# A change to a kernel

A Trainium2 kernel in raw Bass. Each change is traced through the code before it is run; then its result is given, and at the end why.

## The inputs

The reference program's inputs, by name, type and shape:

~~~text
L0_attn_x: float32 [1, 4096, 256]
L0_attn_W_in: float32 [4384, 256]
L0_attn_b_in: float32 [4384]
L0_attn_conv_w: float32 [2304, 4]
L0_attn_dt_bias: float32 [32]
L0_attn_A_log: float32 [32]
L0_attn_D: float32 [32]
L0_attn_norm_w: float32 [2048]
L0_attn_W_out: float32 [256, 2048]
L0_attn_b_out: float32 [256]
L0_ffn_w_gate: float32 [16, 256]
L0_ffn_w1_e: float32 [16, 128, 256]
L0_ffn_w3_e: float32 [16, 128, 256]
L0_ffn_w2_e: float32 [16, 256, 128]
L0_ffn_w1_s: float32 [256, 256]
L0_ffn_w3_s: float32 [256, 256]
L0_ffn_w2_s: float32 [256, 256]
L1_attn_Wq: float32 [256, 256]
L1_attn_gq: float32 [256]
L1_attn_bq: float32 [256]
L1_attn_Wk: float32 [256, 256]
L1_attn_gk: float32 [256]
L1_attn_bk: float32 [256]
L1_attn_Wv: float32 [256, 256]
L1_attn_gv: float32 [256]
L1_attn_bv: float32 [256]
L1_attn_Wp: float32 [256, 256]
L1_attn_bp: float32 [256]
L1_ffn_Wg: float32 [8, 256]
L1_ffn_W1: float32 [8, 512, 256]
L1_ffn_W2: float32 [8, 512, 256]
L1_ffn_W3: float32 [8, 256, 512]
~~~

## The kernel

This version passes the check below. Parts that the changes do not touch are left out, as marked.

~~~python
import numpy as np
import concourse.bass as bass
from concourse import mybir
from contextlib import ExitStack
F32 = mybir.dt.float32
I32 = mybir.dt.int32
ALU = mybir.AluOpType
ACT = mybir.ActivationFunctionType
AX = mybir.AxisListType
ds = bass.ds
P = 128
S, D = 4096, 256
T = S // P
KD = D // P
LN_EPS = 1e-5
BIG = 4
GT = BIG * P
NG = T // BIG
H, HP, N = 32, 64, 128
INTER = H * HP
CH = INTER // P
CC = CH + 2
TAPS = 4
TB = 2
BLK = TB * P
NB = S // BLK
NQ = 4
HQ = H // NQ
CQ = CH // NQ
GW = HQ * HP
STEPS = TB * NQ
VB = 4
VW = P // VB
FAR = -1.0e30
SSD_EPS = 1e-5
# ... lines 36 to 41 stand in the diff
SM0 = E0 + H
N_LOADS = 7
HD = 16
BN_EPS = 1e-5
V_TH, SHARP = 1.0, 4.0
class Step:
# ... lines 48 to 53 left out
    def slot(self, ring):
        return self.n % ring
# ... lines 56 to 60 left out
def reached(eng, sem, step, ring=0, per=1):
# ... lines 62 to 64 left out
def landed(eng, sems, step, ring=0):
    at = step.back(ring)
    if at.n >= 0:
        eng.wait_ge(sems[at.slot(len(sems))], at.rounds(len(sems)) * 16 + 16)
class Chain:
    def __init__(self, eng, sem):
        self.eng, self.sem, self.count = eng, sem, 0
# ... lines 72 to 75 left out
def bcast(ap, n):
    return ap.unsqueeze(2).to_broadcast([ap.shape[0], ap.shape[1], n])
def middle(ap, n):
    return ap.unsqueeze(1).to_broadcast([ap.shape[0], n, ap.shape[1]])
def tokens(dram, t, n=1):
    return dram.rearrange("(t p) d -> p t d", p=P)[:, ds(t, n), :]
class Semaphores:
    def __init__(self, nc, lasting):
        self.nc, self.lasting, self.ctx, self.numbers = nc, lasting, ExitStack(), []
# ... lines 85 to 90 left out
    def __exit__(self, *_):
        with self.nc.Block() as block:
            @block.sync
            def _(sp):
                at = sorted(self.numbers)
                while at:
                    n = 1
                    while n < len(at) and at[n] == at[0] + n:
                        n += 1
                    sp.sem_clear(range(at[0], at[0] + n))
                    at = at[n:]
        self.ctx.close()
def constants(nc, top, sem):
    sb = lambda n, s, d=F32: top.enter_context(nc.sbuf_tensor(n, s, d))
# ... lines 105 to 107 left out
        "before": sb("before", [P, P]),
# ... lines 109 to 111 left out
    with nc.Block() as block:
        @block.gpsimd
        def _(pool):
            nc.gpsimd.memset(k["ident"][:], 0.0).then_inc(zeroed, 1)
            nc.gpsimd.memset(k["upto"][:], 1.0).then_inc(zeroed, 1)
            nc.gpsimd.memset(k["before"][:], 1.0).then_inc(zeroed, 1)
            nc.gpsimd.memset(k["ones"][:], 1.0).then_inc(zeroed, 1)
            pool.wait_ge(zeroed, 4)
            for name, op, fill in (("ident", ALU.not_equal, 1.0), ("upto", ALU.is_ge, 0.0),
                                   ("before", ALU.is_gt, 0.0)):
                nc.gpsimd.affine_select(out=k[name][:], in_=k[name][:], compare_op=op, fill=fill, base=0,
# ... lines 123 to 129 stand in the diff
    with ctx:
        known = stats is not None
        stats = stats if known else sb("stats", [P, T, 6])
# ... lines 133 to 139 left out
        s_xn, s_row = sem(tag + "xn_done"), [sem(f"{tag}rows_stored{n}") for n in range(4)]
        s_t, s_tc, s_p, s_pc, s_q, s_qc = (sem(tag + n) for n in (
            "transposed", "xnT_kept", "projected", "proj_kept", "proj_turned", "small_kept"))
        with nc.Block() as block:
            @block.sync
            def _(sp):
                if x_dram is not None:
                    for n in range(4):
                        sp.dma_start(xs[:, n * 8:n * 8 + 8, :], tokens(x_dram, n * 8, 8)).then_inc(s_x[n], 16)
                for load in loads:
                    load(sp)
                def step(s):
                    g = s.back(1)
                    if g.inside(NG):
                        reached(sp, s_xn, g)
                        sp.dma_start(tokens(rows, g.n * BIG, BIG), xn[:, g.slot(4)]).then_inc(s_row[g.slot(4)], 16)
                pipeline(NG, 1, step)
                for r in range(4):
                    sp.wait_ge(s_row[r], NG // 4 * 16)
            @block.vector
            def _(dve):
                if not known:
                    for n in range(4):
                        dve.wait_ge(s_x[n], 16)
                        for i in range(n * T // 16, (n + 1) * T // 16):
                            for u in range(4):
                                one = lambda a: a[:, ds(i * 4 + u, 1), :].rearrange("p a s -> p (a s)")
                                nc.vector.bn_stats(one(stats), one(xs)).then_inc(s_stats, 1)
# ... lines 168 to 179 left out
                def step(s):
                    if s.inside(NG):
                        reached(dve, s_t, s, 4)
                        landed(dve, s_row, s, 4)
                        for u in range(BIG):
                            t = s.n * BIG + u
                            one = lambda a: a[:, ds(t, 1)]
                            ins = nc.vector.tensor_scalar(xn[:, s.slot(4), u, :],
                                                          xs[:, ds(t, 1), :].rearrange("p a d -> p (a d)"),
# ... lines 189 to 191 left out
                    if q.inside(NG):
                        reached(dve, s_q, q)
                        nc.vector.tensor_copy(small[:, ds(q.n * BIG, BIG), :],
                                              q_ps[:].rearrange("p (t c) -> p t c", t=BIG)[:, :, 0:ns]).then_inc(s_qc, 1)
                pipeline(NG, 3, step)
# ... lines 197 to 202 stand in the diff
                    if g.inside(NG):
                        reached(act, s_t, g)
                        for c in range(KD):
                            ins = nc.scalar.activation(xnT[:, c, ds(g.n * GT, GT)], t_ps[g.slot(2)][c][:], ACT.Copy)
                        ins.then_inc(s_tc, 1)
                    p = s.back(2)
                    if p.inside(NG):
                        reached(act, s_q, p, 2)
                        reached(act, s_p, p)
                        nc.scalar.activation(proj[:, p.slot(2), :], p_ps[:], ACT.Copy).then_inc(s_pc, 1)
                pipeline(NG, 3, step)
            @block.tensor
            def _(pe):
                def step(s):
# ... lines 217 to 225 left out
                    if p.inside(NG):
                        reached(pe, s_pc, p, 1)
                        reached(pe, s_tc, p)
                        for c in range(KD):
                            ins = nc.tensor.matmul(p_ps[:], w_small[:, c, :], xnT[:, c, ds(p.n * GT, GT)],
# ... lines 231 to 233 left out
                    if q.inside(NG):
                        reached(pe, s_qc, q, 1)
                        reached(pe, s_pc, q)
                        for u in range(BIG):
                            ins = nc.tensor.transpose(q_ps[:, u * P:(u + 1) * P],
# ... lines 239 to 245 stand in the diff
    with ctx:
        sc, masked, sel, wgt, rank, pos, tmp = (sb(n, [P, T, e_n]) for n in (
            "sc", "masked", "sel", "wgt", "rank", "pos", "rtmp"))
        cmp = sb("cmp", [P, T, e_n, e_n])
        gs, grank, pair, gcmp = (sb(n, [P, T, GR0]) for n in ("gs", "grank", "pair", "gsel")) if groups else (None,) * 4
        gpc = sb("gcmp", [P, T, GR0, GR0]) if groups else None
        row = sb("row", [P, T])
        onesT = k["ones"][:, 0:T]
        incl = sb("incl", [P, T, e_n])
        cnt, ntf, endt, base = (sb(n, [P, e_n]) for n in ("cnt", "ntf", "endt", "base"))
        nti = sb("nti", [P, e_n], I32)
# ... lines 257 to 267 stand in the diff
        s_cz = sem(tag + "comparisons_zeroed")
        s_iota, s_pad, s_zero, s_zeroed = (sem(tag + n) for n in ("iotas", "pads", "filled", "table_filled"))
        W = T * e_n
        with nc.Block() as block:
            @block.scalar
            def _(act):
                if groups:
                    nc.scalar.activation(sc[:], small[:, :, 0:e_n], ACT.Sigmoid).then_inc(s_sc, 1)
                else:
                    nc.scalar.activation(sc[:], small[:, :, 0:e_n], ACT.Copy).then_inc(s_sc, 1)
                    act.wait_ge(s_e, 1)
                    nc.scalar.activation(wgt[:], tmp[:], ACT.Exp).then_inc(s_ex, 1)
                if extra:
                    extra["scalar"](act)
            @block.tensor
            def _(pe):
                pe.wait_ge(s_sel, 1)
                nc.tensor.matmul(within[:, 0:W], k["before"][:], sel[:].rearrange("p t e -> p (t e)"),
                                 start=True, stop=True)
                nc.tensor.matmul(totals[:, 0:W], k["ones"][:], sel[:].rearrange("p t e -> p (t e)"),
                                 start=True, stop=True).then_inc(s_pre, 1)
                if extra:
                    extra["tensor"](pe)
            @block.gpsimd
            def _(pool):
                for buf in (gpc, cmp) if groups else (cmp,):
                    nc.gpsimd.memset(buf[:], 0.0).then_inc(s_cz, 1)
# ... lines 295 to 311 stand in the diff
            def _(dve):
                link = Chain(dve, s_ch)
                v = nc.vector
                def ranks(dst, src, n, buf):
                    for e in range(n):
                        one = src[:, :, e:e + 1]
                        if e + 1 < n:
                            ins = v.tensor_tensor(buf[:, :, e + 1:, e], one.to_broadcast([P, T, n - 1 - e]), src[:, :, e + 1:], ALU.is_ge)
# ... lines 320 to 367 left out
                link(v.tensor_tensor_scan(endt[:], k["ones"][:, 0:e_n], ntf[:], 0.0, ALU.mult, ALU.add))
                link(v.tensor_tensor(base[:], endt[:], ntf[:], ALU.subtract))
                link(v.tensor_tensor(pos[:], incl[:], tot, ALU.subtract))
                link(v.tensor_tensor(pos[:], pos[:], within[:, 0:W].rearrange("p (t e) -> p t e", e=e_n), ALU.add))
                link(v.scalar_tensor_tensor(pos[:], middle(base[:], T), float(P), pos[:], ALU.mult, ALU.add))
                for q in range(k_n):
                    link(v.scalar_tensor_tensor(tmp[:], rank[:], float(q), pos[:], ALU.is_equal, ALU.mult))
                    link(v.tensor_reduce(posf[:, :, q], tmp[:], AX.X, ALU.add))
                    link(v.scalar_tensor_tensor(tmp[:], rank[:], float(q), wgt[:], ALU.is_equal, ALU.mult))
# ... lines 377 to 385 stand in the diff
                link(v.tensor_scalar(etab[:], ef[:], float(e_n - 1), None, ALU.min))
                if extra:
                    extra["vector"](dve)
def scatter_slots(pool, posi, pay, table, tiles, k_n, s_scat):
    for t in tiles:
        for q in range(k_n):
            pool.indirect_dma_start(table, bass.IndirectOffsetOnAxis(posi[:, t, q:q + 1], 0),
                                    pay[:, t, q, :], None).then_inc(s_scat, 16)
def decay_work(nc, ctx, sem, k, small, bias_dt, a_log, dt, tabs, acum_dram, eacum_dram, w_out, norm_col, s_weights, big):
    sb = lambda n, s, d=F32: ctx.enter_context(nc.sbuf_tensor(n, s, d))
    ps = lambda n: ctx.enter_context(nc.psum_tensor(n, [P, GT], F32))
# ... lines 397 to 411 left out
        link = Chain(pool, s_ch)
# ... lines 413 to 424 left out
        link = Chain(dve, s_rec)
# ... lines 426 to 440 left out
        link = Chain(dve, s_ch2)
# ... lines 442 to 449 left out
    def scalar(act):
# ... lines 451 to 463 left out
        nc.scalar.activation(tabs[:, :, 1:3, :].rearrange("p t a h -> p t (a h)"),
                             tabs[:, :, 1:3, :].rearrange("p t a h -> p t (a h)"), ACT.Exp).then_inc(s_exp, 1)
# ... lines 466 to 477 left out
    def sync(sp):
# ... lines 479 to 481 left out
        for b in range(1, VB):
            sp.dma_start(acum_dram.rearrange("t q b h l -> (t q) b h l")[:, b, :, 0:b * VW],
                         far[:, :, 0:b * VW].to_broadcast([P, HQ, b * VW])).then_inc(s_st, 16)
# ... lines 485 to 495 left out
class Events:
    def __init__(self, sem, per, base=0):
        self.sem, self.per, self.base = sem, per, base
    def wait(self, eng, i, n):
        value = i * self.per + n + self.base
# ... lines 501 to 503 left out
def slots(body):
    for n in range(NB * NQ + DEPTH):
        def at(lag):
            i, q = divmod(n - lag, NQ)
# ... lines 508 to 514 stand in the diff
    PW = BLK + OLD
    with ctx:
        cv = sb("cv", [P, 6, BLK])
# ... lines 518 to 527 left out
        y1 = sb("y1", [P, GW])
        hdd = sb("hdd", [P, 2, GW])
        state = sb("state", [P, INTER])
        sq = sb("sq", [P, 2, CQ, P])
        sqacc = sb("sqacc", [P, TB, CQ, P])
# ... lines 533 to 538 stand in the diff
        ev = lambda name, per, base=0: Events(sem("m_" + name), per, base)
        conv_of = lambda c: c + 2 if c < CH else c - CH
        chunk_of = lambda n: n - 2 if n >= 2 else CH + n
# ... lines 542 to 550 left out
        squared, summed = ev("squared", STEPS), ev("squares_summed", STEPS - TB)
        outd, mok = ev("out_done", STEPS), ev("mo_kept", 1)
        ss_done, ss_kept = ev("ss_done", 1), ev("ss_kept", 1)
# ... lines 554 to 560 stand in the diff
            first = [0, 1] if q == 0 else []
            own = [conv_of(q * CQ + c) for c in range(CQ)]
            soon = first + own[:2]
            return soon + [None] * (4 - len(soon)), own[2:]
# ... lines 565 to 574 stand in the diff
                        src = acum_dram[ds(i * TB + t, 1), q].rearrange("a b h l -> (a b) (h l)")
                        sp.dma_start(ar[:, s % 4].rearrange("p h l -> p (h l)"),
                                     src.unsqueeze(1).to_broadcast([VB, VW, HQ * P])).then_inc(s_ar[s % 4], 16)
# ... lines 578 to 584 left out
                slots(body)
                sp.wait_ge(s_mo, NB * 16 + 16)
# ... lines 587 to 592 stand in the diff
                    s = q * TB + t
                    pool.wait_ge(s_er[t], (i * NQ + q) * 16 + 16)
                    c_copied.wait(pool, i, 1)
                    g.tensor_tensor(er[:, t], er[:, t], middle(cT[:, t * P:(t + 1) * P], HQ), ALU.mult).then_inc(scaled.sem, 1)
                def weigh(i, q, t):
# ... lines 598 to 601 left out
                    g.tensor_tensor(hdd[:, s % 2].rearrange("p (h c) -> p h c", c=HP),
                                    hdt[:, q % 2, t].rearrange("p (h c) -> p h c", c=HP),
                                    bcast(tb[:, t, 0, q * HQ:(q + 1) * HQ], HP), ALU.mult).then_inc(hddd.sem, 1)
                def age(i, q, t):
# ... lines 606 to 609 left out
                    g.tensor_tensor(sv, sv, bcast(tb[:, t, 1, q * HQ:(q + 1) * HQ], HP), ALU.mult).then_inc(aged.sem, 1)
# ... lines 611 to 617 left out
                def body(w, u, v):
                    if w:
# ... lines 620 to 627 stand in the diff
                        scale(i, q, 0)
                        weigh(i, q, 0)
# ... lines 630 to 633 left out
                        add_squares(*v, 1)
                    if u:
# ... lines 636 to 642 stand in the diff
                act.wait_ge(s_bias, 1)
                def first_tap(i, n):
# ... lines 645 to 647 left out
                    a(cv[:, n % 6, :], hp[n % 2][:, OLD:PW], ACT.Identity, bias=bsum[:, c:c + 1],
                      scale=conv[:, c, OLD:TAPS]).then_inc(heva.sem, 1)
# ... lines 650 to 658 left out
                def gate(i, q, c):
# ... lines 660 to 663 left out
                    a(gT[:, q % 2 * CQ + c, :], gp[:, 0:BLK], ACT.Silu, bias=bias[:, cc:cc + 1]).then_inc(gkept.sem, 1)
# ... lines 665 to 674 left out
                def exps(i, q, t):
# ... lines 676 to 678 left out
                    for h in range(HQ):
                        row = ar[:, s % 4, h, :]
                        ins = a(row, row, ACT.Exp, bias=ta[:, t, q * HQ + h:q * HQ + h + 1])
                    ins.then_inc(exped.sem, 1)
                def body(w, u, v):
# ... lines 684 to 701 left out
                    if v and v[1] == NQ - 1:
# ... lines 703 to 705 left out
                        a(mo[:].rearrange("p t d -> p (t d)"), out_ps[:], ACT.Copy).then_inc(mok.sem, 1)
# ... lines 707 to 714 left out
            def _(dve):
# ... lines 716 to 814 left out
            def _(pe):
# ... lines 816 to 830 left out
                def turn(i, n):
                    turn_kept.wait(pe, i, n)
                    silued.wait(pe, i, n // 2 + 1 if n >= 2 else 1)
                    for t in range(TB):
                        rows = slice(t * P, (t + 1) * P)
# ... lines 836 to 919 left out
def expert_loads(wup, up, wdn, down, nu, nd):
    def load(q, e, s):
# ... lines 922 to 942 stand in the diff
        d_ps = [ps("d0"), ps("d1")] if UB == 1 else [ps("d0")] * 2
        RD = 2 if UB == 1 else 1
# ... lines 945 to 957 stand in the diff
                    if n:
                        sp.wait_ge(s_w, 32 * n)
                    load(sp, n, s_w)
                    if n == 0:
                        for t in range(U, nt, U):
                            sp.dma_start(tab[:, t:t + U, :], entries[:, t:t + U, :]).then_inc(s_rest, 16)
                sp.wait_ge(s_w, 32 * e_n)
            @block.gpsimd
            def _(pool):
                def gather(n):
                    if n in (0, U):
                        pool.wait_ge(s_tab if n == 0 else s_rest, 16 if n == 0 else (nt // U - 1) * 16)
                    if n >= XR:
                        pool.wait_ge(s_xt, n - XR + 1)
                        pool.wait_ge(s_xg[n % XR], n // XR * 16)
                    pool.indirect_dma_start(xg[:, n % XR, :], None, rows,
# ... lines 974 to 988 stand in the diff
                    a = s.back(1)
                    if a.inside(nt):
                        reached(act, s_up, a)
                        reached(act, s_hid, a, 2)
                        nc.scalar.activation(sil[:, a.slot(2), :], u_ps[a.slot(2)][0][:, 0:f], ACT.Silu).then_inc(s_sil, 1)
                    b = s.back(2)
                    if b.inside(nt):
                        reached(act, s_ht, b)
                        reached(act, s_dn, b, 2)
                        nc.scalar.activation(hidT[:, b.slot(2), :], h_ps[:, 0:f], ACT.Copy).then_inc(s_hk, 1)
                pipeline(nt, 3, step)
            @block.vector
            def _(dve):
                v = nc.vector
                def step(s):
                    if s.inside(nt):
                        reached(dve, s_xt, s)
                        reached(dve, s_up, s, 2)
                        v.tensor_copy(xgT[:, s.slot(2)].rearrange("p c t -> p (c t)"), x_ps[:, 0:D]).then_inc(s_xk, 1)
                    a = s.back(1)
                    if a.inside(nt):
                        reached(dve, s_sil, a)
# ... lines 1011 to 1023 stand in the diff
                held = {}
                def expert(s):
                    if s.n not in held:
                        held[s.n] = pe.value_load(etab[0:1, ds(s.n, 1)], min_val=0, max_val=e_n - 1)
                    return held[s.n]
                def step(s):
                    if s.inside(nt):
# ... lines 1031 to 1036 left out
                    if a.inside(nt):
                        e = expert(a)
                        pe.wait_ge(s_w, e * 32 + 32)
# ... lines 1040 to 1065 left out
def join_phase(nc, sem, xs, x_dram, mo_dram, ss, b_out, xnT, w13s, w2s, y_dram, stats):
    ctx = ExitStack()
    sb = lambda n, s, d=F32: ctx.enter_context(nc.sbuf_tensor("j_" + n, s, d))
    ps = lambda n: ctx.enter_context(nc.psum_tensor("j_" + n, [P, GT], F32))
    FSC = FS // P
    by_token = y_dram[0:S * K0, :].rearrange("(s k) d -> s (k d)", k=K0)
    with ctx:
# ... lines 1073 to 1077 left out
        d_ps = [ps(f"d{n}") for n in range(BIG)]
# ... lines 1079 to 1083 left out
        with nc.Block() as block:
            @block.sync
            def _(sp):
                def step(s):
                    if s.inside(T):
                        r = s.slot(BIG)
                        sp.wait_ge(s_dk, s.n + 1)
                        sp.dma_start(xr[:, r:r + 1, :], tokens(x_dram, s.n)).then_inc(s_in[r], 16)
                        sp.dma_start(mr[:, r:r + 1, :], tokens(mo_dram, s.n)).then_inc(s_in[r], 16)
                        sp.dma_start(yg[:, r:r + 1].rearrange("p t k d -> p t (k d)"),
                                     tokens(by_token, s.n)).then_inc(s_yg[r], 16)
                pipeline(T, 0, step)
            @block.gpsimd
            def _(pool):
                pool.sem_inc(s_ys, 2)
                for g in range(0, NG):
                    for u in range(BIG):
                        b, t = part[:, u % 2, :], g * BIG + u
                        pool.wait_ge(s_dk, t + BIG - 1)
                        pool.wait_ge(s_yg[u], g * 16 + 16)
                        nc.gpsimd.tensor_tensor(b, yg[:, u, 0, :], yg[:, u, 1, :], ALU.add).then_inc(s_pc, 1)
                        pool.wait_ge(s_pc, t * 2 + 1)
                        nc.gpsimd.tensor_tensor(b, b, yg[:, u, 2, :], ALU.add).then_inc(s_pc, 1)
                        pool.wait_ge(s_pc, t * 2 + 2)
                        nc.gpsimd.tensor_tensor(b, b, yg[:, u, 3, :], ALU.add).then_inc(s_ys, 1)
            @block.scalar
            def _(act):
                act.wait_ge(s_v, 1)
                nc.scalar.activation(rs[:], ss[:], ACT.Sqrt).then_inc(s_std, 1)
                for g in range(0, NG):
                    for c in range(FSC):
                        act.wait_ge(s_up, g * FSC + c + 1)
                        act.wait_ge(s_hs, g * FSC + 1)
                        nc.scalar.activation(sil[:, c, :], h1[c][:], ACT.Silu).then_inc(s_sil, 1)
            @block.vector
            def _(dve):
# ... lines 1120 to 1155 left out
            def _(pe):
# ... lines 1157 to 1181 left out
def attn_phase(nc, sem, k, xs, xnT, w_qkv, w_p, bn_g, bn_b, bp, s_weights, n_weights, posi, pay, table):
    ctx = ExitStack()
    sb = lambda n, s, d=F32: ctx.enter_context(nc.sbuf_tensor("a_" + n, s, d))
    R = 3 * KD
    SCALE = HD ** -0.5
    with ctx:
        raw = sb("raw", [P, R, S])
        stats = sb("stats", [P, R, NG, 6])
# ... lines 1190 to 1194 left out
        s_scat = sem.lasting("a_scattered")
# ... lines 1196 to 1202 left out
        with nc.Block() as block:
            @block.gpsimd
            def _(pool):
                nc.gpsimd.memset(mask[:], 1.0).then_inc(s_m, 1)
                m3 = mask[:].rearrange("p (h d) -> p h d", d=HD)
                for n, (op, base, sign) in enumerate(((ALU.is_ge, 0, 1), (ALU.is_ge, HD - 1, -1))):
                    pool.wait_ge(s_m, n + 1)
                    nc.gpsimd.affine_select(out=m3, in_=m3, compare_op=op, fill=0.0, base=base,
                                            pattern=[[-sign * HD, P // HD], [0, HD]], channel_multiplier=sign).then_inc(s_m, 1)
                pool.wait_ge(s_weights, 16 * n_weights)
                nc.gpsimd.tensor_tensor(xs[:], xs[:], middle(bp[:], T), ALU.add).then_inc(s_bp, 1)
                scatter_slots(pool, posi, pay, table, range(T), K1, s_scat)
                pool.wait_ge(s_scat, T * K1 * 16)
            @block.tensor
            def _(pe):
# ... lines 1218 to 1264 left out
            def _(act):
# ... lines 1266 to 1274 left out
                def v_step(s):
                    if s.inside(NG):
                        reached(act, s_vt, s, 2)
                        for c in range(KD):
                            r = 2 * KD + c
                            ins = nc.scalar.activation(vs[:, s.slot(2), c, :], raw[:, r, ds(s.n * GT, GT)], ACT.Sigmoid,
                                                       bias=a_b[:, r:r + 1], scale=a_s[:, r:r + 1])
# ... lines 1282 to 1285 left out
                def o_step(s):
                    if s.inside(NG):
                        reached(act, s_o, s, 2)
                        reached(act, s_qk, s, 2)
                        for c in range(KD):
                            for dst, r in ((qk, c), (kk, KD + c)):
                                ins = nc.scalar.activation(dst[:, s.slot(2), c, :], raw[:, r, ds(s.n * GT, GT)], ACT.Sigmoid,
                                                           bias=a_b[:, r:r + 1], scale=a_s[:, r:r + 1])
# ... lines 1294 to 1296 left out
            def _(dve):
# ... lines 1298 to 1344 left out
                def o_step(s):
                    if s.inside(NG):
                        reached(dve, s_q, s)
                        v.tensor_tensor(qk[:, s.slot(2)], qk[:, s.slot(2)], kk[:, s.slot(2)], ALU.mult).then_inc(s_qk, 1)
# ... lines 1349 to 1357 left out
def last_phase(nc, sem, xs, y_dram, out):
    ctx = ExitStack()
    sb = lambda n, s, d=F32: ctx.enter_context(nc.sbuf_tensor("l_" + n, s, d))
    by_token = y_dram[0:S * K1, :].rearrange("(s k) d -> s (k d)", k=K1)
    with ctx:
        yg = sb("yg", [P, 4, BIG, K1, D])
        y, o = sb("y", [P, 2, BIG, D]), sb("o", [P, 4, BIG, D])
        s_y, s_o = sem("l_y_summed"), sem("l_summed")
        s_yg = [sem(f"l_loaded{n}") for n in range(4)]
        s_st = sem("l_stored")
        with nc.Block() as block:
            @block.scalar
            def _(act):
                for g in range(NG):
                    if g >= 4:
                        act.wait_ge(s_y, g - 3)
                    act.dma_start(yg[:, g % 4].rearrange("p t k d -> p t (k d)"),
                                  tokens(by_token, g * BIG, BIG)).then_inc(s_yg[g % 4], 16)
            @block.vector
            def _(dve):
                for g in range(NG):
                    dve.wait_ge(s_yg[g % 4], g // 4 * 16 + 16)
                    if g >= 4:
                        dve.wait_ge(s_st, (g - 3) * 16)
                    nc.vector.tensor_tensor(y[:, g % 2], yg[:, g % 4, :, 0, :], yg[:, g % 4, :, 1, :], ALU.add).then_inc(s_y, 1)
                    dve.wait_ge(s_y, g + 1)
                    nc.vector.tensor_tensor(o[:, g % 4], y[:, g % 2], xs[:, g * BIG:(g + 1) * BIG, :], ALU.add).then_inc(s_o, 1)
            @block.sync
            def _(sp):
                for g in range(NG):
                    sp.wait_ge(s_o, g + 1)
                    if g:
                        sp.wait_ge(s_st, g * 16)
                    sp.dma_start(tokens(out, g * BIG, BIG), o[:, g % 4]).then_inc(s_st, 16)
                sp.wait_ge(s_st, NG * 16)
def program(nc, x, w_proj, b_proj, b_dt, conv_w, dt_bias, a_log, d_col, norm_col, w_out, b_out,
            w_small0, w_dt, w13, w2, w13_s, w2_s, w_qkv, w_p, bn_g, bn_b, bp, w_gate1, w12, w3, out):
    dram = lambda n, s, d=F32: nc.dram_tensor(n, s, d, kind="Internal").ap()
# ... lines 1396 to 1402 stand in the diff
        sem = lambda n: top.enter_context(nc.semaphore(n))
        sb0 = lambda ctx: (lambda n, s, d=F32: ctx.enter_context(nc.sbuf_tensor(n, s, d)))
        k = constants(nc, top, sem)
        sb = sb0(top)
# ... lines 1407 to 1419 stand in the diff
            bias, conv, dcol, ncol = sb("bias", [P, CH + CC]), sb("conv", [P, CC, TAPS]), sb("dcol", [P, CH]), sb("ncol", [P, CH])
            with ExitStack() as pre:
                sb = sb0(pre)
                small = sb("small0", [P, T, SM0])
                bias_dt, alog = sb("bias_dt", [P, 2, H]), sb("alog", [P, H])
                with ExitStack() as first:
                    sb = sb0(first)
# ... lines 1427 to 1437 stand in the diff
                            sp.dma_start(wsm[:, :, 0:E0], w_small0).then_inc(s_sm, 16)
                            sp.dma_start(wsm[:, :, E0:SM0], w_dt).then_inc(s_sm, 16)
                            sp.wait_ge(s_sm, 32)
                    pairs = ((bias, b_proj), (conv, conv_w), (dcol, d_col), (ncol, norm_col),
                             (bias_dt[:, 0, :], row(b_dt)), (bias_dt[:, 1, :], row(dt_bias)), (alog, row(a_log)))
# ... lines 1443 to 1460 stand in the diff
        wsm1 = sb0(top)("wsm1", [P, KD, P])
        stats1 = sb0(top)("stats1", [P, T, 6])
        with ExitStack() as e:
# ... lines 1464 to 1466 left out
            with nc.Block() as block:
                @block.vector
                def _(dve):
                    nc.vector.memset(wsm1[:], 0.0).then_inc(s_z1, 1)
                @block.sync
                def _(sp):
                    for d, s in ((w13s, w13_s), (w2s, w2_s), (b_out_sb, row(b_out))):
                        sp.dma_start(d[:], s).then_inc(s_sh, 16)
                    sp.wait_ge(s_z1, 1)
                    for d, s in ((wqkv[:], w_qkv), (wp[:], w_p), (g_sb[:], bn_g), (b_sb[:], bn_b), (bp_sb[:], row(bp)),
                                 (wsm1[:, :, 0:E1], w_gate1)):
                        sp.dma_start(d, s).then_inc(s_w1, 16)
                    sp.wait_ge(s_sh, 48)
                    sp.wait_ge(s_w1, 96)
            with Semaphores(nc, sem) as own:
                join_phase(nc, own, xs, x, mo, ss, b_out_sb, xnT, w13s, w2s, y0, stats1)
        with ExitStack() as e:
            small = sb0(e)("small1", [P, T, E1])
            with Semaphores(nc, sem) as own:
                norm_phase(nc, own, "n1_", k, xs, None, xnT, rows, wsm1, small, E1, [], stats1)
            with Semaphores(nc, sem) as own:
                route_phase(nc, own, "r1_", k, small, E1, K1, NT1, False, posi1, pay1, etab1, table1)
        with Semaphores(nc, sem) as own:
            attn_phase(nc, own, k, xs, xnT, wqkv, wp, g_sb, b_sb, bp_sb, s_w1, 6, posi1, pay1, table1)
        with ExitStack() as e:
            sb = sb0(e)
# ... lines 1493 to 1499 stand in the diff
    a = {n: np.asarray(v) for n, v in i.items()}
    kp = lambda m: np.ascontiguousarray(m.T.reshape(-1, P, m.shape[0]).transpose(1, 0, 2))
# ... lines 1502 to 1535 left out
~~~

## The check

Each version is built for the chip and then run in the instruction-level simulator with its race detector on. The run must end, and the outputs must be finite and agree with the reference within bounds. A version can fail by a data race, a semaphore race, a deadlock, NaN or inf, wrong values, a read of memory that it has not written, or a refusal by the build. The simulator fills memory that was never written with NaN and refuses most reads of bytes that still belong to an earlier tile.

## Change 1, to the kernel above

~~~diff
--- before.py
+++ after.py
@@ -36,6 +36,8 @@
 E0, K0, F0, GR0, TG0 = 16, 4, 128, 4, 2
 E1, K1, F1 = 8, 2, 512
 PAY = 3
+TAG = 2
+RW = D + TAG
 NT0 = S * K0 // P + E0
 NT1 = S * K1 // P + E1
 FS = 256
@@ -123,7 +125,7 @@
                                         pattern=[[1, P]], channel_multiplier=-1).then_inc(built, 1)
             pool.wait_ge(built, 3)
     return k
-def norm_phase(nc, sem, tag, k, xs, x_dram, xnT, rows, w_small, small, ns, loads, stats=None):
+def norm_phase(nc, sem, tag, k, xs, x_dram, xnT, rows, w_small, small, ns, loads, stats=None, blank=None):
     ctx = ExitStack()
     sb = lambda n, s, d=F32: ctx.enter_context(nc.sbuf_tensor(tag + n, s, d))
     ps = lambda n: ctx.enter_context(nc.psum_tensor(tag + n, [P, GT], F32))
@@ -197,6 +199,8 @@
             @block.scalar
             def _(act):
                 act.wait_ge(s_small, 7)
+                if blank:
+                    blank(act)
                 nc.scalar.activation(tmp[:], var[:], ACT.Sqrt).then_inc(s_std, 1)
                 def step(s):
                     g = s.back(1)
@@ -239,7 +243,7 @@
                                                       proj[:, q.slot(2), u * P:(u + 1) * P], k["ident"][:])
                         ins.then_inc(s_q, 1)
                 pipeline(NG, 3, step)
-def route_phase(nc, sem, tag, k, small, e_n, k_n, nt, groups, posi, pay, etab, table, extra=None):
+def route_phase(nc, sem, tag, k, small, e_n, k_n, nt, groups, posi, pay, etab, table=None, extra=None):
     ctx = ExitStack()
     sb = lambda n, s, d=F32: ctx.enter_context(nc.sbuf_tensor(tag + n, s, d))
     ps = lambda n: ctx.enter_context(nc.psum_tensor(tag + n, [P, GT], F32))
@@ -257,11 +261,11 @@
         posf = sb("posf", [P, T, k_n])
         gates = sb("gates", [P, T, k_n])
         tokid, rowid = sb("tokid", [P, T], I32), sb("rowid", [P, T, k_n], I32)
-        padid = sb("padid", [P, nt], I32)
         ji, jf = sb("ji", [1, nt], I32), sb("jf", [1, nt])
         ecmp = sb("ecmp", [1, nt, e_n])
         ef = sb("ef", [1, nt])
-        fill = sb("fill", [P, nt, PAY], I32)
+        if table is not None:
+            padid, fill = sb("padid", [P, nt], I32), sb("fill", [P, nt, PAY], I32)
         within, totals = ps("within"), ps("totals")
         s_sc, s_ch, s_sel, s_pre, s_e, s_ex = (sem(tag + n) for n in (
             "scores", "route_chain", "selected", "counted", "exp_in", "exp_out"))
@@ -295,17 +299,19 @@
                 nc.gpsimd.iota(tokid[:], pattern=[[P, T]], base=0, channel_multiplier=1).then_inc(s_iota, 1)
                 nc.gpsimd.iota(ji[:], pattern=[[1, nt]], base=0, channel_multiplier=0).then_inc(s_iota, 1)
                 nc.gpsimd.iota(rowid[:], pattern=[[P * k_n, T], [1, k_n]], base=0, channel_multiplier=k_n).then_inc(s_iota, 1)
-                nc.gpsimd.iota(padid[:], pattern=[[1, nt]], base=S * k_n, channel_multiplier=nt).then_inc(s_pad, 1)
-                nc.gpsimd.memset(fill[:], 0).then_inc(s_pad, 1)
-                pool.wait_ge(s_pad, 2)
-                nc.gpsimd.tensor_copy(fill[:, :, 2], padid[:]).then_inc(s_zero, 1)
+                if table is not None:
+                    nc.gpsimd.iota(padid[:], pattern=[[1, nt]], base=S * k_n, channel_multiplier=nt).then_inc(s_pad, 1)
+                    nc.gpsimd.memset(fill[:], 0).then_inc(s_pad, 1)
+                    pool.wait_ge(s_pad, 2)
+                    nc.gpsimd.tensor_copy(fill[:, :, 2], padid[:]).then_inc(s_zero, 1)
                 if extra:
                     extra["gpsimd"](pool)
             @block.sync
             def _(sp):
-                sp.wait_ge(s_zero, 1)
-                sp.dma_start(table.rearrange("(p a) b -> p a b", p=P), fill[:]).then_inc(s_zeroed, 16)
-                sp.wait_ge(s_zeroed, 16)
+                if table is not None:
+                    sp.wait_ge(s_zero, 1)
+                    sp.dma_start(table.rearrange("(p a) b -> p a b", p=P), fill[:]).then_inc(s_zeroed, 16)
+                    sp.wait_ge(s_zeroed, 16)
                 if extra:
                     extra["sync"](sp)
             @block.vector
@@ -377,9 +383,11 @@
                     link(v.tensor_reduce(gates[:, :, q], tmp[:], AX.X, ALU.add))
                 link(v.tensor_copy(posi[:], posf[:]))
                 dve.wait_ge(s_iota, 3)
-                link(v.tensor_copy(pay[:, :, :, 0], bcast(tokid[:], k_n)))
-                link(v.tensor_copy(pay[:, :, :, 1].bitcast(F32), gates[:]))
-                link(v.tensor_copy(pay[:, :, :, 2], rowid[:]))
+                if table is not None:
+                    link(v.tensor_copy(pay[:, :, :, 0], bcast(tokid[:], k_n)))
+                last = pay.shape[3] - 1
+                link(v.tensor_copy(pay[:, :, :, last - 1].bitcast(F32), gates[:]))
+                link(v.tensor_copy(pay[:, :, :, last], rowid[:]))
                 link(v.tensor_copy(jf[:], ji[:]))
                 link(v.tensor_tensor(ecmp[:], middle(endt[0:1, :], nt), bcast(jf[:], e_n), ALU.is_le))
                 link(v.tensor_reduce(ef[:], ecmp[:], AX.X, ALU.add))
@@ -508,7 +516,7 @@
             return (i, q) if 0 <= i < NB else None
         body(at(0), at(1), at(2))
 def ssd_phase(nc, sem, k, xpad, w_proj, w_out, bias, conv, d_col, dt, tabs, acum_dram, eacum_dram, ss, mo_dram,
-              posi, pay, table):
+              rows, posi, pay, by_slot, s_blank):
     ctx = ExitStack()
     sb = lambda n, s, d=F32: ctx.enter_context(nc.sbuf_tensor("m_" + n, s, d))
     OLD = TAPS - 1
@@ -533,6 +541,7 @@
         bsum, wsum = sb("bsum", [P, CC]), sb("wsum", [P, OLD, CC])
         early = sb("early", [P, OLD, CC])
         mo = sb("mo", [P, TB, D])
+        xrow = sb("xrow", [P, TB, K0, RW])
         bank = lambda n: ctx.enter_context(nc.psum_tensor("m_" + n, [P, GT], F32))
         hp, gp, up, tr, out_ps = [bank("hp0"), bank("hp1")], bank("gp"), bank("up"), bank("tr"), bank("out")
         yt = [bank("yt0"), bank("yt1")]
@@ -554,7 +563,8 @@
         s_ar = [sem(f"m_rows_loaded{n}") for n in range(4)]
         s_er = [sem(f"m_decay_rows_loaded{n}") for n in range(TB)]
         s_mo = sem("m_mo_stored")
-        s_scat = sem.lasting("m_scattered")
+        s_scat = [sem.lasting(f"m_scattered{n}") for n in range(TB)]
+        s_row = [sem(f"m_token_rows{n}") for n in range(TB)]
         s_bias, s_init, s_dve = (sem("m_" + n) for n in ("tap_bias", "init", "bias_chain"))
         rows_e = eacum_dram.rearrange("t h l -> t (h l)")
         def fresh(q):
@@ -565,10 +575,22 @@
         with nc.Block() as block:
             @block.sync
             def _(sp):
+                def token_rows(i, t):
+                    if i:
+                        sp.wait_ge(s_scat[t], i * (K0 * 16))
+                    row = tokens(rows, i * TB + t)
+                    sp.dma_start(xrow[:, t, :, 0:D], row.to_broadcast([P, K0, D])).then_inc(s_row[t], 16)
+                    sp.dma_start(xrow[:, t, :, D:RW].bitcast(I32), pay[:, i * TB + t]).then_inc(s_row[t], 16)
                 def body(w, u, v):
                     if not w:
                         return
                     i, q = w
+                    if i == 0 and q == 0:
+                        token_rows(0, 0)
+                    if q == 1:
+                        token_rows(i, 1)
+                    if q == NQ - 1 and i + 1 < NB:
+                        token_rows(i + 1, 0)
                     for t in range(TB):
                         s = q * TB + t
                         diag.wait(sp, i, s - 3)
@@ -587,6 +609,7 @@
             @block.gpsimd
             def _(pool):
                 g = nc.gpsimd
+                pool.wait_ge(s_blank, 32)
                 g.memset(state[:], 0.0).then_inc(s_init, 1)
                 pool.wait_ge(s_init, 1)
                 def scale(i, q, t):
@@ -620,8 +643,10 @@
                         i, q = w
                         for n in range(q * TB, q * TB + TB):
                             t, r = divmod(n, K0)
-                            pool.indirect_dma_start(table, bass.IndirectOffsetOnAxis(posi[:, i * TB + t, r:r + 1], 0),
-                                                    pay[:, i * TB + t, r, :], None).then_inc(s_scat, 16)
+                            if r == 0:
+                                pool.wait_ge(s_row[t], i * 32 + 32)
+                            pool.indirect_dma_start(by_slot, bass.IndirectOffsetOnAxis(posi[:, i * TB + t, r:r + 1], 0),
+                                                    xrow[:, t, r, :], None).then_inc(s_scat[t], 16)
                     if u:
                         i, q = u
                         mixed.wait(pool, i, q * TB + TB)
@@ -636,7 +661,8 @@
                         age(i, q, 1)
                         add_squares(i, q, 0)
                 slots(body)
-                pool.wait_ge(s_scat, NB * TB * K0 * 16)
+                for t in range(TB):
+                    pool.wait_ge(s_scat[t], NB * K0 * 16)
             @block.scalar
             def _(act):
                 a = nc.scalar.activation
@@ -922,21 +948,24 @@
         q.dma_start(wup[:, :, e * nu:(e + 1) * nu], up[:, :, e * nu:(e + 1) * nu]).then_inc(s, 16)
         q.dma_start(wdn[:, e * nd:(e + 1) * nd], down[:, e * nd:(e + 1) * nd]).then_inc(s, 16)
     return load
-def expert_phase(nc, sem, tag, k, rows, table, etab, wup, wdown, e_n, f, nt, y_dram, load):
+def expert_phase(nc, sem, tag, k, rows, table, by_slot, etab, wup, wdown, e_n, f, nt, y_dram, load):
     ctx = ExitStack()
     sb = lambda n, s, d=F32: ctx.enter_context(nc.sbuf_tensor(tag + n, s, d))
     ps = lambda n, w=GT: ctx.enter_context(nc.psum_tensor(tag + n, [P, w], F32))
     FC = f // P
     UB = max(1, 2 * f // GT)
     with ctx:
-        U, XR, LAG = 12, 6, 7
-        tab = sb("tab", [P, nt, PAY], I32)
-        xg = sb("xg", [P, XR, D])
+        sorted_rows = by_slot is not None
+        U, XR, LAG, YR = 12, 12 if sorted_rows else 6, 7, 6 if sorted_rows else 4
+        tab = None if sorted_rows else sb("tab", [P, nt, PAY], I32)
+        xg = sb("xg", [P, XR, RW if sorted_rows else D])
         xgT = sb("xgT", [P, 2, KD, P])
         sil = sb("sil", [P, 2, f])
         hid = sb("hid", [P, 2, f])
         hidT = sb("hidT", [P, 2, f])
-        y = sb("y", [P, 4, D])
+        y = sb("y", [P, YR, D])
+        gate_of = lambda n: xg[:, n % XR, D:D + 1] if sorted_rows else tab[:, n, 1:2].bitcast(F32)
+        row_of = lambda n: xg[:, n % XR, D + 1:RW].bitcast(I32) if sorted_rows else tab[:, n, 2:3]
         x_ps = ps("x_ps")
         u_ps = [[ps(f"u{r}{b}") for b in range(UB)] for r in range(2)]
         h_ps = ps("h_ps")
@@ -945,13 +974,29 @@
         s_w = sem(f"{tag}weights")
         s_tab, s_rest = sem(f"{tag}first_entries"), sem(f"{tag}entries")
         s_xg = [sem.lasting(f"{tag}gathered{n}") for n in range(XR)]
-        s_y = [sem.lasting(f"{tag}y_scattered{n}") for n in range(4)]
+        s_y = [sem.lasting(f"{tag}y_scattered{n}") for n in range(YR)]
         s_xt, s_xk, s_up, s_sil, s_hid, s_ht, s_hk, s_dn, s_yk = (sem(tag + n) for n in (
             "x_turned", "x_kept", "up_done", "silu_done", "hidden", "hidden_turned", "hidden_kept",
             "down_done", "y_kept"))
         with nc.Block() as block:
             @block.sync
             def _(sp):
+                def row_tile(n):
+                    if n >= XR:
+                        sp.wait_ge(s_y[(n - XR) % YR], (n - XR) // YR * 16 + 16)
+                    sp.dma_start(xg[:, n % XR, :], by_slot[n * P:(n + 1) * P, :]).then_inc(s_xg[n % XR], 16)
+                if sorted_rows:
+                    row_tile(0)
+                    row_tile(1)
+                    for n in range(e_n):
+                        if n:
+                            sp.wait_ge(s_w, 32 * n)
+                        load(sp, n, s_w)
+                        if 2 + n < XR:
+                            row_tile(2 + n)
+                    for n in range(XR, nt):
+                        row_tile(n)
+                    return
                 entries = table.rearrange("(t p) b -> p t b", p=P)
                 sp.dma_start(tab[:, 0:U, :], entries[:, 0:U, :]).then_inc(s_tab, 16)
                 for n in range(e_n):
@@ -974,15 +1019,15 @@
                                             bass.IndirectOffsetOnAxis(tab[:, n, 0:1], 0)).then_inc(s_xg[n % XR], 16)
                 def scatter(n):
                     pool.wait_ge(s_yk, n + 1)
-                    pool.indirect_dma_start(y_dram, bass.IndirectOffsetOnAxis(tab[:, n, 2:3], 0),
-                                            y[:, n % 4, :], None).then_inc(s_y[n % 4], 16)
+                    pool.indirect_dma_start(y_dram, bass.IndirectOffsetOnAxis(row_of(n), 0),
+                                            y[:, n % YR, :], None).then_inc(s_y[n % YR], 16)
                 for n in range(nt + LAG):
-                    if n < nt:
+                    if n < nt and not sorted_rows:
                         gather(n)
                     if n >= LAG:
                         scatter(n - LAG)
-                for r in range(4):
-                    pool.wait_ge(s_y[r], nt // 4 * 16)
+                for r in range(YR):
+                    pool.wait_ge(s_y[r], nt // YR * 16)
             @block.scalar
             def _(act):
                 def step(s):
@@ -1011,13 +1056,13 @@
                         reached(dve, s_ht, a, 2)
                         second = u_ps[a.slot(2)][UB - 1][:, f * (2 - UB):f * (3 - UB)] if UB == 1 else u_ps[a.slot(2)][1][:, 0:f]
                         v.scalar_tensor_tensor(hid[:, a.slot(2), :], sil[:, a.slot(2), :],
-                                               tab[:, a.n, 1:2].bitcast(F32), second,
+                                               gate_of(a.n), second,
                                                ALU.mult, ALU.mult).then_inc(s_hid, 1)
                     c = s.back(3)
                     if c.inside(nt):
                         reached(dve, s_dn, c)
-                        landed(dve, s_y, c, 4)
-                        v.tensor_copy(y[:, c.slot(4), :], d_ps[c.slot(2)][:, 0:D]).then_inc(s_yk, 1)
+                        landed(dve, s_y, c, YR)
+                        v.tensor_copy(y[:, c.slot(YR), :], d_ps[c.slot(2)][:, 0:D]).then_inc(s_yk, 1)
                 pipeline(nt, 3, step)
             @block.tensor
             def _(pe):
@@ -1396,7 +1441,7 @@
     rows = dram("xn_rows", (S, D))
     acum, eacum = dram("acum_rows_dram", (T, NQ, VB, HQ, P)), dram("eacum_rows_dram", (T, H, P))
     mo = dram("ssd_out", (S, D))
-    table0, table1 = dram("table0", (NT0 * P, PAY), I32), dram("table1", (NT1 * P, PAY), I32)
+    by_slot0, table1 = dram("rows_by_slot0", (NT0 * P, RW)), dram("table1", (NT1 * P, PAY), I32)
     y0, y1 = dram("y_rows0", (S * K0 + NT0 * P, D)), dram("y_rows1", (S * K1 + NT1 * P, D))
     row = lambda ap: ap.partition_broadcast(P)
     with ExitStack() as top:
@@ -1407,13 +1452,14 @@
         xpad = sb("xnT", [P, KD, TAPS - 1 + S])
         xnT = xpad[:, :, TAPS - 1:]
         posi0, posi1 = sb("posi0", [P, T, K0], I32), sb("posi1", [P, T, K1], I32)
-        pay0, pay1 = sb("pay0", [P, T, K0, PAY], I32), sb("pay1", [P, T, K1, PAY], I32)
+        pay0, pay1 = sb("pay0", [P, T, K0, TAG], I32), sb("pay1", [P, T, K1, PAY], I32)
         etab0, etab1 = sb("etab0", [1, NT0], I32), sb("etab1", [1, NT1], I32)
         b_out_sb = sb("b_out_sb", [P, D])
         ss = sb("ss", [P, T])
-        s_w0, s_w1 = sem("layer0_weights"), sem("layer1_weights")
+        s_w0, s_w1, s_blank = sem("layer0_weights"), sem("layer1_weights"), sem("slots_blanked")
         with ExitStack() as ssd:
             sb = sb0(ssd)
+            blank_row, blank_tag = sb("blank_row", [P, 1, D]), sb("blank_tag", [P, NT0, TAG], I32)
             dt = sb("dt", [P, T, H])
             tabs = sb("tabs", [P, T, 3, H])
             wpj, wo = sb("wpj", [P, KD, (CH + CC) * P]), sb("wo", [P, CH, D])
@@ -1427,11 +1473,23 @@
                     xs = sb("xs0", [P, T, D])
                     wsm = sb("wsm0", [P, KD, P])
                     s_sm, s_z = sem("small0_weights"), sem("small0_zeroed")
+                    s_bs = sem("blank_set")
+                    def blank(q):
+                        slots_of = by_slot0.rearrange("(p a) w -> p a w", p=P)
+                        q.wait_ge(s_bs, 3)
+                        q.dma_start(slots_of[:, :, 0:D], blank_row[:].to_broadcast([P, NT0, D])).then_inc(s_blank, 16)
+                        q.dma_start(slots_of[:, :, D:RW].bitcast(I32), blank_tag[:]).then_inc(s_blank, 16)
                     with nc.Block() as block:
                         @block.vector
                         def _(dve):
                             nc.vector.memset(wsm[:], 0.0).then_inc(s_z, 1)
                             nc.vector.memset(xpad[:, :, 0:TAPS - 1], 0.0)
+                        @block.gpsimd
+                        def _(pool):
+                            nc.gpsimd.memset(blank_row[:], 0.0).then_inc(s_bs, 1)
+                            nc.gpsimd.memset(blank_tag[:, :, 0:1], 0).then_inc(s_bs, 1)
+                            nc.gpsimd.iota(blank_tag[:, :, 1:2], pattern=[[1, NT0], [0, 1]], base=S * K0,
+                                           channel_multiplier=NT0).then_inc(s_bs, 1)
                         @block.sync
                         def _(sp):
                             sp.wait_ge(s_z, 1)
@@ -1443,18 +1501,18 @@
                     loads = [lambda sp, d=d, s=s: sp.dma_start(d if isinstance(d, bass.AP) else d[:], s).then_inc(s_w0, 16)
                              for d, s in pairs]
                     with Semaphores(nc, sem) as own:
-                        norm_phase(nc, own, "n0_", k, xs, x, xnT, rows, wsm, small, SM0, loads)
+                        norm_phase(nc, own, "n0_", k, xs, x, xnT, rows, wsm, small, SM0, loads, blank=blank)
                 with ExitStack() as e, Semaphores(nc, sem) as own:
-                    route_phase(nc, own, "r0_", k, small, E0, K0, NT0, True, posi0, pay0, etab0, table0,
+                    route_phase(nc, own, "r0_", k, small, E0, K0, NT0, True, posi0, pay0, etab0, None,
                                 decay_work(nc, e, own, k, small, bias_dt, alog, dt, tabs, acum, eacum, wo, ncol, s_w0, ((wo, w_out), (wpj, w_proj))))
             with Semaphores(nc, sem) as own:
-                ssd_phase(nc, own, k, xpad, wpj, wo, bias, conv, dcol, dt, tabs, acum, eacum, ss, mo, posi0, pay0, table0)
+                ssd_phase(nc, own, k, xpad, wpj, wo, bias, conv, dcol, dt, tabs, acum, eacum, ss, mo, rows, posi0, pay0, by_slot0, s_blank)
         with ExitStack() as e:
             sb = sb0(e)
             wup, wdn = sb("wup0", [P, KD, E0 * 2 * F0]), sb("wdn0", [P, E0 * D])
             load = expert_loads(wup, w13, wdn, w2, 2 * F0, F0 // P * D)
             with Semaphores(nc, sem) as own:
-                expert_phase(nc, own, "e0_", k, rows, table0, etab0, wup, wdn, E0, F0, NT0, y0, load)
+                expert_phase(nc, own, "e0_", k, None, None, by_slot0, etab0, wup, wdn, E0, F0, NT0, y0, load)
         xs = sb0(top)("xs", [P, T, D])
         wqkv, wp = sb0(top)("wqkv", [P, KD, 3 * D]), sb0(top)("wp", [P, KD, D])
         g_sb, b_sb, bp_sb = sb0(top)("g_sb", [P, 3 * KD]), sb0(top)("b_sb", [P, 3 * KD]), sb0(top)("bp_sb", [P, D])
@@ -1493,7 +1551,7 @@
             wup, wdn = sb("wup1", [P, KD, E1 * 2 * F1]), sb("wdn1", [P, E1 * (F1 // P) * D])
             load = expert_loads(wup, w12, wdn, w3, 2 * F1, F1 // P * D)
             with Semaphores(nc, sem) as own:
-                expert_phase(nc, own, "e1_", k, rows, table1, etab1, wup, wdn, E1, F1, NT1, y1, load)
+                expert_phase(nc, own, "e1_", k, rows, table1, None, etab1, wup, wdn, E1, F1, NT1, y1, load)
         with Semaphores(nc, sem) as own:
             last_phase(nc, own, xs, y1, out)
 def layout(i):
~~~

### Trace

1. The diff, in order.
 - Constants TAG=2, RW=258.
 - `norm_phase` takes `blank`, run on the scalar queue after `s_small`.
 - `route_phase` makes `padid`, `fill` and the table write conditional; payload columns are indexed from `last`.
 - `ssd_phase` gets `xrow` [P,2,4,258], `s_scat` and `s_row` (two each), `token_rows` on sync, a wait on `s_blank`, and scatters of whole rows into `by_slot`.
 - `expert_phase` gets a sorted mode: XR=12, YR=6, `row_tile` on sync, gate and row number inside `xg`, no gather.
 - `program` adds `by_slot0`, `blank_row`, `blank_tag`, `s_bs`, `s_blank`, and `pay0` shrinks to two columns.

2. Sizes. NT0 = 4096·4/128+16 = 144, NT1 = 64+8 = 72. `by_slot0` is (18432, 258). `slots_of` maps slot p·144+a. The iota gives 16384 + 144p + a, at most 34815, and `y_rows0` has 34816 rows, so pad rows are unique and in bounds. The iota writes a [P,144,1] view with pattern [[1,144],[0,1]], an integer iota on GpSimd in SBUF, and it covers column 1; the memset covers column 0. The column widths 256 and 2 fill every row of `by_slot0`. Nothing is left unwritten for the pads.

3. Is the blank source ready? Three GpSimd instructions each add 1 to `s_bs`; act does `q.wait_ge(s_bs, 3)`. They write disjoint bytes. Both DMAs are issued from act (HWDGE), without a cast, since both sides of the tag copy are I32. Runs are 1024 and 8 bytes, 18432 of them, 1152 per engine over 16 engines, far under 65,535. `blank_row` and `blank_tag` live in the `ssd` stack. Pool waits `s_blank` 32 before any scatter, and two DMAs of 16 make exactly 32. The write-after-write between blanks and scatters is ordered, and the buffers cannot be freed before the DMAs end.

4. Route for layer 0. `pay0` has last = 1: column 0 receives `gates`, column 1 `rowid`. For layer 1 last = 2: token, gate, row as before. With `table` None the sync block drops `s_zero` and `s_zeroed` together with the increments that fed them; `s_iota` still reaches 3. No wait remains without its increment in the printed lines.

5. Token rows, first trip. SP at (0,0): no wait, loads rows of tile 0 broadcast four times and `pay[:, 0]` [P,4,2], `s_row[0]` → 32. Pool at (0,0): n=0, t=0, r=0, waits 0·32+32 = 32. At q=1, n=2,3 use t=0. At q=2, n=4 has r=0, t=1 and waits `s_row[1]` 32, loaded by SP at q=1. At q=3, n=6,7. All eight rows are scattered.
 Who wrote `rows`? `norm_phase` stored them and sync waited on all four `s_row` there. `pay0` and `posi0` come from the route block.

6. Can `xrow` be overwritten while a scatter reads it? `token_rows(i+1, 0)` at (i,3) waits `s_scat[0]` ≥ (i+1)·64; each i gives four scatters of 16 = 64. For i=7 the value is 512. `token_rows(i, 1)` waits i·64, the count of all scatters through i-1. Can newer scatters fill the count? Those of iteration i need `s_row[t]` at i·32+32, which needs the reload after this very wait. The Trainium skill's DMA page warns that two DMAs in flight on one semaphore can satisfy an intermediate count. Here only full group totals are awaited, and the next group is issued only after that wait, so that warning is met, for `s_row` as well. Last: i+1 < 16 stops at block 15, and pool ends on 16·64 = 1024 for both.

7. Does the new SP wait close a cycle? SP at (i,3) waits for scatters pool issues at its slots (i,0) and (i,1). Before these, pool finishes the u and v parts of slot (i,0), which concern (i-1,3) and (i-1,2); their `er` and `ar` loads were issued by SP at or before (i-1,3). SP at (i,1) waits for scatters of pool slot (i-1,3), whose preceding work concerns (i-1,1) and earlier. Pool at (i,2) waits on SP directly only for loads of (i,1). The waits point backwards.

8. Expert phase, layer 0. Is the ring order right? SP issues tiles 0 and 1, then 2..11 between weight loads, then 12..143. `row_tile(12)` waits `s_y[0]` 16, the landing of scatter 0. `row_tile(18)` waits `s_y[0]` 32, scatter 6. `row_tile(143)` waits for 131: 131%6 = 5, 21·16+16 = 352, scatter 131 is the 22nd on that semaphore. Scatter 6 cannot be issued early, since DVE's `landed(dve, s_y, c, YR)` waits for scatter 0 before refilling y slot 0. Exact.

9. Readers of `xg` slot n%12: PE's transpose, DVE's `gate_of`, Pool's `row_of`. Scatter n follows `s_yk`, which follows down, hidden and transpose of tile n, and its descriptors use the offsets. Its landing is after all three reads, so the reload is safe. Conversely, DVE and Pool reach these bytes through `s_sil` and `s_yk`, chained from PE's work after the tile was loaded. PE's own wait on `s_xg` lies in left-out lines; each tile still gives 16 on `s_xg[n % XR]`, as the gather did.
 Starvation? Scatter n-12 needs DVE's step n-9, whose rows are loaded already. The pool loop never touches the removed gather. End waits: 144//6·16 = 384, exact; layer 1: 72//4·16 = 288, exact.

10. `return` skips `sp.wait_ge(s_w, 32 * e_n)`. Could weights still be in flight when `s_w` is cleared? Used tiles total at most 143, since 16384 rows in 16 experts give at most 128+15. Hence `endt` of all 16 experts is ≤ 143, so `ef` for tile 143 is 16, clipped to 15, and PE waits 15·32+32 = 512. Every load is covered before the block ends.

11. Operands. The gate is a [P,1] fp32 SBUF scalar. The row number is a bitcast I32 [P,1] offset. Scatter payload is 258 fp32 matching the 258-wide DRAM row. The integer bits sit in column 257; the matmul path uses D = 256 features, though its slices are left out. Pads have x = 0 and gate 0, giving finite zeros in pad rows that nobody reads.

12. Space. In the SSD phase growth is 8256 (`xrow`) + 1024 + 1152 − 512 = 9920 bytes. The phase has left-out buffers, so its total cannot be formed. Norm grows under 2 KiB; route loses `fill` and `padid` (1728+576). Expert 0 gains `xg` and y but loses `tab`. Semaphores grow by some fourteen.

13. Forecast. No fault follows from the printed lines. The riskiest new access is the reload of `xg` slot n%12 while a scatter still reads its row numbers, closed by `sp.wait_ge(s_y[(n - XR) % YR], (n - XR) // YR * 16 + 16)`. The remaining doubt is SBUF space in the SSD phase. A pass is expected.

Verdict before the run: it passes the check (chance of passing: 80 in 100).

### Result

The version passed the check. It also gave the right result on a Trainium2 chip.

## Why change 1 passed

A near version failed with a semaphore race:

~~~text
SemaphoreRace: PE (I-22175) waits for semaphore $197 e0_weights >= 32, which can be met by SP (I-19112) (incremented it to 16), SP (I-19113) (incremented it to 32) and also by SP (I-19118) (incremented it to 80), SP (I-19119) (incremented it to 96): on hardware the wait may pass after either.
~~~

From that version to this one:

~~~diff
--- before.py
+++ after.py
@@ -990,4 +990,6 @@
                     row_tile(1)
                     for n in range(e_n):
+                        if n:
+                            sp.wait_ge(s_w, 32 * n)
                         load(sp, n, s_w)
                         if 2 + n < XR:
~~~

The easiest place to break was the shared weight semaphore in the new `sorted_rows` loop. Each `load(sp, n, s_w)` issues two DMAs of 16, and PE waits with `pe.wait_ge(s_w, e * 32 + 32)`. The added lines `if n:` and `sp.wait_ge(s_w, 32 * n)` hold load n back until all 32·n increments of the earlier loads have arrived. The value 32 can then come only from load 0, 64 only from loads 0 and 1, and so on to 512.

The near version lacks exactly those two lines. Its message says that `e0_weights >= 32` can be met by SP I-19112 and I-19113, whose increments to 16 and 32 are load 0, and also by I-19118 and I-19119, whose increments to 80 and 96 are load 2. PE could start on expert 0 before its weights had landed. The Trainium skill's DMA page states the rule: a DMA's engines finish independently, so DMAs in flight on one semaphore can fill an earlier one's count. The message confirms it, and the other loop of `expert_phase` carries the same wait. That the near version reads stale weights on a chip was not run.

Elsewhere, `token_rows` waits for whole groups of 64 and `row_tile` for scatter n-12.

The trace in hindsight. The forecast was right, but no step weighed the line the near version lacked. Steps 5 to 9 closed the new `xrow` and `xg` reuse soundly. Step 8 mentions loads only as "between weight loads", and step 10 treats `s_w` only at the end of the block, so the intermediate PE waits stayed unexamined. One number is off. Step 12: "Semaphores grow by some fourteen"; the printed changes add 13: `s_blank`, `s_bs`, one in `s_scat`, two in `s_row`, six in `s_xg`, two in `s_y`. Step 9 (PE's `s_xg` wait), step 7 (SP's `er` loads, the waits on `ar` and part of Pool's `body`) and step 11 (the matmul slices) leaned on left-out lines. The pass settles the SBUF doubt of step 12.

To carry over. When a new loop issues several DMAs on one shared semaphore, check that each increment which a wait does not count is held back until the increments it counts have all arrived, or until that wait has passed, if a consumer waits for intermediate values.
